# A change to a kernel

A Trainium2 kernel in Tile for eight cores. Each change is traced through the code before it is run; then its result is given, and at the end why.

## The inputs

From the reference program:

~~~python
kernel_name = 'mk_prb_d1_jaxref_r8_52eec8'
~~~

The reference program's inputs, by name, type and shape, before any split over the cores:

~~~text
L0_attn_x: bfloat16 [8, 1024, 128]
L0_attn_W_qkv: bfloat16 [128, 384]
L0_attn_W_o: bfloat16 [128, 128]
L0_ffn_centroids: bfloat16 [8, 128]
L0_ffn_ln_g: bfloat16 [8, 128]
L0_ffn_ln_b: bfloat16 [8, 128]
L0_ffn_w1: bfloat16 [8, 512, 128]
L0_ffn_b1: bfloat16 [8, 512]
L0_ffn_w2: bfloat16 [8, 128, 512]
L0_ffn_b2: bfloat16 [8, 128]
~~~

## The kernel

This version passes the check below.

~~~python
import numpy as np
import ml_dtypes
from contextlib import ExitStack
from concourse import mybir
import concourse.bass as bass
from concourse.libnrt import PhysicalAddress, get_dma_mask_from_physical, logical_to_physical_core_id
BF = mybir.dt.bfloat16
F16 = mybir.dt.float16
F32 = mybir.dt.float32
ALU = mybir.AluOpType
ACT = mybir.ActivationFunctionType
AX = mybir.AxisListType
ET = mybir.EngineType
ALLC = ("core_a", "core_b", "hbm")
EPS = 1e-5
CAP = 64
def input_shard_spec():
    return {
        "L0_attn_x": (ALLC, None, None),
        "L0_ffn_ln_g": (ALLC, None),
        "L0_ffn_ln_b": (ALLC, None),
        "L0_ffn_w1": (ALLC, None, None),
        "L0_ffn_b1": (ALLC, None),
        "L0_ffn_w2": (ALLC, None, None),
    }
def _consts():
    p = np.arange(128)
    tri = (p[:, None] < p[None, :]).astype(np.float64)
    cm = (np.arange(32)[None, :] >= (p % 32)[:, None]).astype(np.float64)
    gm = ((p % 4)[:, None] == (np.arange(32) // 8)[None, :]).astype(np.float64)
    hm = ((p % 4)[:, None] == np.arange(4)[None, :]).astype(np.float64)
    e64 = np.tile(64.0 * np.arange(8), 8)[None, :].repeat(128, 0)
    prio = np.tile(8.0 - np.arange(8), 8)[None, :].repeat(128, 0)
    return np.concatenate([tri, cm, gm, hm, e64, prio], 1).astype(ml_dtypes.bfloat16)
def kernel(tc, ins, outs):
    nc = tc.nc
    out = outs[0]
    V, S, G, T = nc.vector, nc.scalar, nc.gpsimd, nc.tensor
    c2_np = _consts()
    c2_d = nc.inline_tensor(c2_np, name="cst")
    groups = [list(range(8))]
    with ExitStack() as stack:
        sb = stack.enter_context(tc.sbuf_pool(name="sb", bufs=1))
        dp = stack.enter_context(tc.tile_pool(name="dp", bufs=1, space=bass.MemoryType.DRAM))
        psp = stack.enter_context(tc.psum_pool(name="psp", bufs=1))
        def pa(dt=F32, n=512):
            return psp.tile([128, n], dt, name="pa", tag="pa", bufs=5)
        def pf(dt=F32, n=512):
            return psp.tile([128, n], dt, name="pf", tag="pf", bufs=3)
        def sbt(shape, dt, name):
            return sb.tile(shape, dt, name=name)
        wl1 = sbt([128, 8, 512], BF, "wl1")
        wl2 = sbt([128, 8, 512], BF, "wl2")
        land = [sbt([128, 7, 2, 128], BF, f"land{k}") for k in range(4)]
        cc = stack.enter_context(tc.collective(
            replica_groups=groups, shared_outs=[wl1[:], wl2[:]] + [t[:] for t in land], sems=6))
        stack.enter_context(tc.manual_schedule(engines={ET.PE, ET.Activation, ET.DVE, ET.Pool, ET.SP}))
        x = sbt([128, 8, 128], BF, "x")
        xr = ins["L0_attn_x"][0].rearrange("(b p) d -> p b d", p=128)
        wq = sbt([128, 3, 128], BF, "wq")
        cent = sbt([8, 128], BF, "cent")
        w1 = sbt([128, 4, 128], BF, "w1")
        lg = sbt([128, 1], BF, "lg")
        lb = sbt([128, 1], BF, "lb")
        c2 = sbt([128, c2_np.shape[1]], BF, "c2")
        b1 = sbt([1, 512], BF, "b1")
        w2 = sbt([128, 512], BF, "w2")
        b2 = sbt([128, 4, 128], BF, "b2")
        xp = sbt([128, 4, 2, 128], BF, "xp")
        wo = sbt([128, 128], BF, "wo")
        S.preload_act_table_set("natural_log_exp_and_others")
        nc.sync.dma_start(out=x[:, 0:4, :], in_=xr[:, 0:4, :])
        nc.sync.dma_start(out=x[:, 4:8, :], in_=xr[:, 4:8, :])
        nc.sync.dma_start(out=wq[:], in_=ins["L0_attn_W_qkv"][:, :].rearrange("d (t n) -> d t n", t=3))
        nc.sync.dma_start(out=cent[:], in_=ins["L0_ffn_centroids"][:, :])
        nc.sync.dma_start(out=w1[:], in_=ins["L0_ffn_w1"][0].rearrange("(p c) d -> p c d", c=4))
        nc.sync.dma_start(out=lg[:], in_=ins["L0_ffn_ln_g"][:, :].rearrange("o d -> d o"))
        nc.sync.dma_start(out=lb[:], in_=ins["L0_ffn_ln_b"][:, :].rearrange("o d -> d o"))
        nc.sync.dma_start(out=c2[:], in_=c2_d[:, :])
        nc.sync.dma_start(out=b1[:], in_=ins["L0_ffn_b1"][:, :])
        nc.sync.dma_start(out=w2[:], in_=ins["L0_ffn_w2"][0])
        nc.sync.dma_start(out=wo[:], in_=ins["L0_attn_W_o"][:, :])
        b2r = ins["L0_ffn_b2"][:, :].rearrange("(q h) d -> h q d", h=2)
        for h in range(2):
            nc.sync.dma_start(out=b2[64 * h:64 * h + 64], in_=b2r[h:h + 1].broadcast_to([64, 4, 128]))
        nc.sync.dma_start(out=xp[:], in_=ins["L0_attn_x"][0].rearrange("(k p t) d -> p k t d", p=128, t=2))
        tri, cm, gm = c2[:, 0:128], c2[:, 128:160], c2[:, 160:192]
        e64, prio = c2[:, 196:260], c2[:, 260:324]
        ones = sbt([128, 128], BF, "ones")
        V.memset(ones[:], 1.0)
        ident = sbt([128, 128], BF, "ident")
        G.affine_select(out=ident[:], in_=ones[:], pattern=[[-1, 128]], compare_op=ALU.is_equal, fill=0.0, base=0, channel_multiplier=1)
        eps1 = sbt([128, 1], F32, "eps1")
        V.memset(eps1[:], EPS)
        A = sbt([128, 128], BF, "A")
        cen = sbt([128, 128], BF, "cen")
        V.tensor_scalar(cen[:], ident[:], -1.0 / 128, None, ALU.add)
        iot = sbt([128, 512], F16, "iot")
        G.iota(iot[:], pattern=[[1, 512]], base=0, channel_multiplier=0, allow_small_or_imprecise_dtypes=True)
        sidx = sbt([128, 4], F32, "sidx")
        G.iota(sidx[:], pattern=[[128, 4]], base=0, channel_multiplier=1, allow_small_or_imprecise_dtypes=True)
        vm = sbt([128, 3, 8, 128], BF, "vm")
        V.memset(vm[:, 0:2].rearrange("p j b n -> p (j b n)").bitcast(F32), 0.0)
        kx = sbt([128, 32, 4, 32], BF, "kx")
        vx = sbt([128, 32, 128], BF, "vx")
        G.memset(vx[:].rearrange("p c n -> p (c n)").bitcast(F32), 0.0)
        Sf = sbt([128, 32, 128], BF, "Sf")
        G.memset(Sf[:].rearrange("p c n -> p (c n)").bitcast(F32), 0.0)
        xT = sbt([128, 1024], BF, "xT")
        st = sbt([128, 8, 6], F32, "st")
        mv = sbt([128, 8, 2], F32, "mv")
        mu = mv[:, :, 0]
        var = mv[:, :, 1]
        wc = sbt([128, 3, 128], BF, "wc")
        wks = sbt([128, 16], F32, "wks")
        cT = sbt([128, 8], BF, "cT")
        w1t = sbt([128, 512], BF, "w1t")
        h_ps = pf()
        for _ in range(28):
            T.matmul(h_ps[:, 0:80], ones[:], ones[:, 0:80], start=True, stop=True)
        for h in range(2):
            xt_ps = pa(BF, 512)
            for b in range(4):
                T.transpose(xt_ps[:, 128 * b:128 * b + 128], x[:, 4 * h + b, :], ident[:])
            S.copy(xT[:, 512 * h:512 * h + 512], xt_ps[:])
        wk_ps = pf(F32, 128)
        T.matmul(wk_ps[:], cen[:], wq[:, 1, :].rearrange("p (g h e) -> p g e h", g=4, h=4), start=True, stop=True)
        ct_ps = pf(BF, 8)
        T.transpose(ct_ps[:], cent[:], ident[0:8, 0:8])
        wm_ps = pa(F32, 256)
        T.matmul(wm_ps[:, 0:128], cen[:], wq[:, 0, :].rearrange("p (g h e) -> p g e h", g=4, h=4), start=True, stop=True)
        T.matmul(wm_ps[:, 128:256], cen[:], wq[:, 2, :], start=True, stop=True)
        wt_ps = pf(BF, 1024)
        for c in range(4):
            T.transpose(wt_ps[:, 128 * c:128 * c + 128], w1[:, c, :], ident[:])
        def ghe(t):
            return t.rearrange("p (g e h) -> p g h e", g=4, h=4)
        for b in range(6):
            V.bn_stats(st[:, b, :], x[:, b, :])
        V.tensor_reduce(wks[:].rearrange("p (g h) -> p g h", h=4), ghe(wk_ps[:]), axis=AX.X, op=ALU.add)
        V.bn_stats(st[:, 6, :], x[:, 6, :])
        V.tensor_scalar(wks[:], wks[:], 0.125, None, ALU.mult)
        V.bn_stats(st[:, 7, :], x[:, 7, :])
        V.tensor_tensor(wc[:, 0, :].rearrange("p (g e h) -> p g e h", g=4, h=4), wk_ps[:].rearrange("p (g e h) -> p g e h", g=4, h=4),
                        wks[:].rearrange("p (g h) -> p g h", h=4).unsqueeze(2).broadcast_to([128, 4, 8, 4]), ALU.subtract)
        for b in range(8):
            V.bn_aggr(mv[:, b, :], st[:, b, :])
        S.copy(cT[:], ct_ps[:])
        S.copy(wc[:, 1:3, :].rearrange("p t n -> p (t n)"), wm_ps[:])
        S.copy(w1t[:], wt_ps[:, 0:512])
        lnv = sbt([128, 8], F32, "lnv")
        sa = sbt([128, 8, 3], F32, "sa")
        nm1, r1p, r1 = sa[:, :, 0], sa[:, :, 1], sa[:, :, 2]
        al = sbt([128, 8], F32, "al")[:]
        r1sq = sbt([128, 8], F32, "r1sq")
        S.activation(lnv[:], var, ACT.Ln, bias=eps1[:])
        S.activation(r1sq[:], lnv[:], ACT.Exp, scale=-1.0)
        lgf = sbt([128, 1], F32, "lgf")
        G.tensor_copy(lgf[:], lg[:])
        G.tensor_scalar(A[:], ident[:], lgf[:], None, ALU.mult)
        G.tensor_scalar(A[0:1, :], ones[0:1, :], lgf[0:1, :], -1.0, ALU.mult, ALU.mult)
        G.tensor_copy(A[:, 0:1], lb[:])
        hm = sbt([128, 4], F32, "hm")
        G.tensor_copy(hm[:], c2[:, 192:196])
        qT = sbt([128, 1024], BF, "qT")
        v = sbt([128, 8, 128], BF, "v")
        kn = sbt([128, 8, 128], BF, "kn")
        ssq = sbt([128, 128], F32, "ssq")
        sq = sbt([128, 1024], BF, "sq")
        kk_ps = [pa() for _ in range(2)]
        af_ps = pf(F32, 72)
        def kmm(h):
            for b in range(4):
                T.matmul(kk_ps[h][:, 128 * b:128 * b + 128], xT[:, 512 * h + 128 * b:512 * h + 128 * b + 128], wc[:, 0, :], start=True, stop=True)
            S.square(sq[:, 512 * h:512 * h + 512], kk_ps[h][:])
        v_ps = []
        def vmm(h):
            v_ps.append(pa())
            for b in range(4):
                T.matmul(v_ps[h][:, 128 * b:128 * b + 128], xT[:, 512 * h + 128 * b:512 * h + 128 * b + 128], wc[:, 2, :], start=True, stop=True)
        T.matmul(af_ps[:, 64:72], ones[:], cT[:], start=True, stop=True)
        for b in range(8):
            T.matmul(af_ps[:, 8 * b:8 * b + 8], xT[:, 128 * b:128 * b + 128], cT[:], start=True, stop=True)
        kmm(0)
        S.activation(r1, lnv[:], ACT.Exp, scale=-0.5)
        kmm(1)
        vmm(0)
        def e3(t):
            return t.rearrange("p (b e) -> p b e", e=8)
        def be(t):
            return t.unsqueeze(2).broadcast_to([128, 8, 8])
        def h3(t):
            return t.rearrange("p (b h) -> p b h", h=16)
        def bh(t):
            return t.unsqueeze(2).broadcast_to([128, 8, 16])
        vv = sbt([128, 8], F32, "vv")
        r8 = sbt([128, 8], F32, "r8")
        aff = sbt([128, 64], F32, "aff")
        tmp = sbt([128, 64], F32, "tmp")
        mx = sbt([128, 8], F32, "mx")
        eq = sbt([128, 64], F32, "eq")
        m2 = sbt([128, 8], F32, "m2")
        oh = sbt([128, 64], BF, "oh")
        lim = sbt([128, 8], F32, "lim")
        lnv2 = sbt([128, 8], F32, "lnv2")
        r12 = sbt([128, 8], F32, "r12")
        nm2 = sbt([128, 8], F32, "nm2")
        xh = sbt([128, 8, 128], BF, "xh")
        G.memset(xh[:, :, 0:1], 1.0)
        def sumsq(i):
            V.tensor_reduce(ssq[:, 16 * i:16 * i + 16].rearrange("p (g h) -> p g h", h=4), ghe(sq[:, 128 * i:128 * i + 128]), axis=AX.X, op=ALU.add)
        V.tensor_tensor(e3(tmp[:]), af_ps[:, 64:72].unsqueeze(1).broadcast_to([128, 8, 8]), be(mu), ALU.mult)
        V.tensor_tensor(vv[:], var, r1sq[:], ALU.mult)
        V.tensor_tensor(aff[:], af_ps[:, 0:64], tmp[:], ALU.subtract)
        V.tensor_scalar(r8[:], r1sq[:], 0.125, None, ALU.mult)
        V.tensor_reduce(mx[:], e3(aff[:]), axis=AX.X, op=ALU.max)
        sumsq(0)
        V.tensor_tensor(e3(eq[:]), e3(aff[:]), be(mx[:]), ALU.is_equal)
        sumsq(1)
        V.tensor_tensor(eq[:], eq[:], prio, ALU.mult)
        sumsq(2)
        S.activation(lnv2[:], vv[:], ACT.Ln, bias=eps1[:])
        V.tensor_tensor(lnv2[:], lnv2[:], lnv[:], ALU.add)
        V.tensor_reduce(m2[:], e3(eq[:]), axis=AX.X, op=ALU.max)
        V.tensor_tensor(al, mx[:], r1, ALU.mult)
        sumsq(3)
        V.tensor_tensor(e3(oh[:]), e3(eq[:]), be(m2[:]), ALU.is_equal)
        wf_ps = pf()
        T.matmul(wf_ps[:], A[:], w1t[:], start=True, stop=False)
        T.matmul(wf_ps[:], ident[0:1, :], b1[:].rearrange("o (p c) -> o c p", c=4), start=False, stop=True)
        q_ps = [pa() for _ in range(2)]
        def qmm(h):
            T.matmul(q_ps[h][:], wc[:, 1, :], xT[:, 512 * h:512 * h + 512], start=True, stop=True)
        qmm(0)
        cum_ps = pf(F32, 64)
        oh4 = oh[:].rearrange("p (g t e) -> p g t e", t=2, e=8)
        cum4 = cum_ps[:].rearrange("p (g t e) -> p g t e", t=2, e=8)
        T.matmul(cum4[:, :, 0, :], tri, oh4[:, :, 0, :], start=True, stop=False)
        T.matmul(cum4[:, :, 0, :], ones[0:1, :], e64[0:1, 0:32].rearrange("o (g e) -> o g e", e=8), start=False, stop=True)
        T.matmul(cum4[:, :, 1, :], tri, oh4[:, :, 1, :], start=True, stop=False)
        T.matmul(cum4[:, :, 1, :], ones[0:1, :], e64[0:1, 0:32].rearrange("o (g e) -> o g e", e=8), start=False, stop=False)
        T.matmul(cum4[:, :, 1, :], ones[:], oh4[:, :, 0, :], start=False, stop=True)
        sp = sbt([128, 2, 4, 3], F32, "sp")
        alp = sbt([128, 2, 4, 1], F32, "alp")
        xp2 = sbt([128, 4, 2, 128], F32, "xp2")
        def pair(src, dst, n, name):
            bounce = dp.tile([128, 8 * n], F32, name=name)
            nc.sync.dma_start(out=bounce[:], in_=src)
            br = bounce[:].rearrange("(q t) (k h s) -> h q t k s", t=2, h=2, s=n)
            def read():
                for h in range(2):
                    for t in range(2):
                        nc.sync.dma_start(out=dst[64 * h:64 * h + 64, t], in_=br[h, :, t])
            return read
        def xres(k, t, eng=S):
            sc, sh = sp[:, t, k, 1:2], sp[:, t, k, 0:1]
            if eng is S:
                S.activation(xp2[:, k, t, :], xp[:, k, t, :], ACT.Identity, bias=sh, scale=sc)
            else:
                eng.tensor_scalar(xp2[:, k, t, :], xp[:, k, t, :], sc, sh, ALU.mult, ALU.add)
        G.tensor_tensor(nm1, mu, r1, ALU.mult)
        G.tensor_scalar(r1p, r1, 1.0, None, ALU.add)
        G.tensor_scalar(nm1, nm1, -1.0, None, ALU.mult)
        G.memset(vm[:, 2].rearrange("p b n -> p (b n)").bitcast(F32), 0.0)
        G.memset(kx[:, 16:32].rearrange("p c h s -> p (c h s)").bitcast(F32), 0.0)
        sp_read = pair(sa[:].rearrange("p b s -> p (b s)"), sp, 3, "sbounce")
        sumsq(4)
        V.tensor_tensor(tmp[:], oh[:], e64, ALU.mult)
        sumsq(5)
        V.tensor_reduce(lim[:], e3(tmp[:]), axis=AX.X, op=ALU.add)
        S.copy(v[:, 0:4, :].rearrange("p b d -> p (b d)"), v_ps[0][:])
        S.activation(r12[:], lnv2[:], ACT.Exp, scale=-0.5)
        sumsq(6)
        V.tensor_scalar(lim[:], lim[:], CAP - 0.5, None, ALU.add)
        sumsq(7)
        V.scalar_tensor_tensor(nm2[:], mu, -1.0, r12[:], ALU.mult, ALU.mult)
        wp1 = sbt([128, 512], BF, "wp1")
        S.copy(wp1[:], wf_ps[:])
        cc.remote_dma_broadcast_einops(wl1[:], wp1[:], remote_sem=cc.sems[0], repeat="R p f -> S p R f")
        cc.wait_inc(cc.sems[0], 16, acquire=[wl1[:]])
        for b in range(4):
            G.tensor_scalar(xh[:, b, 1:128], x[:, b, 1:128], r12[:, b:b + 1], nm2[:, b:b + 1], ALU.mult, ALU.add)
        S.copy(qT[:, 0:512], q_ps[0][:])
        vmm(1)
        S.copy(v[:, 4:8, :].rearrange("p b d -> p (b d)"), v_ps[1][:])
        for j in range(3):
            nc.sync.dma_start(out=vm[0:32 * j + 32, j, :, :], in_=v[0:32 * j + 32, :, :])
        qmm(1)
        w2t_ps = pf(BF, 1024)
        for c in range(4):
            T.transpose(w2t_ps[:, 128 * c:128 * c + 128], w2[:, c:512:4], ident[:])
        h_ps = pf()
        for _ in range(2):
            T.matmul(h_ps[:], xT[:, 0:128], xT[:, 0:512], start=True, stop=True)
        pos = sbt([128, 8], F32, "pos")
        posh = sbt([128, 8], F16, "posh")
        ovf = sbt([128, 8], BF, "ovf")
        P = sbt([128, 8, 512], BF, "P")
        def knorm(h):
            V.tensor_tensor(
                kn[:, 4 * h:4 * h + 4, :].rearrange("p b (g e h) -> p (b g) e h", g=4, h=4),
                kk_ps[h][:].rearrange("p (x e h) -> p x e h", e=8, h=4),
                ssq[:, 64 * h:64 * h + 64].rearrange("p (x h) -> p x h", h=4).unsqueeze(2).broadcast_to([128, 16, 8, 4]), ALU.mult)
        def onehot(b, eng=V):
            eng.tensor_scalar(P[:, b, :], iot[:], pos[:, b:b + 1], None, ALU.is_equal)
        V.tensor_tensor(tmp[:], cum_ps[:], oh[:], ALU.mult)
        V.tensor_tensor(h3(ssq[:]), h3(ssq[:]), bh(r8[:]), ALU.mult)
        S.activation(ssq[:], ssq[:], ACT.Ln, bias=eps1[:])
        S.activation(ssq[:], ssq[:], ACT.Exp, scale=-0.5)
        S.activation(al, al, ACT.Exp, scale=-1.0)
        V.tensor_reduce(pos[:], e3(tmp[:]), axis=AX.X, op=ALU.add)
        V.tensor_tensor(ovf[:], pos[:], lim[:], ALU.is_ge)
        V.scalar_tensor_tensor(pos[:], ovf[:], 4096.0, pos[:], ALU.mult, ALU.add)
        for b in range(4):
            onehot(b)
        V.tensor_copy(posh[:], pos[:])
        prow = dp.tile([1, 1024], F16, name="prow")
        pb = sbt([128, 1024], F16, "pb")
        nc.sync.dma_start(out=prow[0].rearrange("(b p) -> p b", p=128), in_=posh[:])
        sp_read()
        nc.sync.dma_start(out=pb[:], in_=prow[:].broadcast_to([128, 1024]))
        V.tensor_tensor(h3(ssq[:]), h3(ssq[:]), bh(r1sq[:]), ALU.mult)
        knorm(0)
        knorm(1)
        V.tensor_scalar(al, al, 1.0, None, ALU.add)
        V.reciprocal(al, al)
        wp2 = sbt([128, 512], BF, "wp2")
        S.copy(wp2[:], w2t_ps[:, 0:512])
        for b in range(4, 8):
            G.tensor_scalar(xh[:, b, 1:128], x[:, b, 1:128], r12[:, b:b + 1], nm2[:, b:b + 1], ALU.mult, ALU.add)
        def vexp(i):
            for h in range(4):
                for j in range(4):
                    G.tensor_copy(
                        vx[32 * h:32 * h + 32].rearrange("s (b j) (g h d) -> s j b g h d", j=4, g=4, h=4)[:, j, 4 * i:4 * i + 4, :, h, :],
                        v[32 * j:32 * j + 32, 4 * i:4 * i + 4, :].rearrange("s b (g h d) -> s b g h d", g=4, h=4)[:, :, :, h, :])
        vexp(0)
        cc.remote_dma_broadcast_einops(wl2[:], wp2[:], remote_sem=cc.sems[1], repeat="R p f -> S p R f")
        cc.wait_inc(cc.sems[1], 16, acquire=[wl2[:]])
        cnt = sbt([1, 8], F32, "cnt")
        flag = sbt([1, 1], F32, "flag")
        I32 = mybir.dt.int32
        over = [None]
        def count():
            n_ps = pf(F32, 8)
            T.matmul(n_ps[0:1, :], ones[:, 0:1], ovf[:], start=True, stop=True)
            S.activation(cnt[:], n_ps[0:1, :], ACT.Copy, accum_out=flag[:])
        def load():
            over[0] = nc.values_load(flag[:].bitcast(I32), engines=[ET.PE, ET.Activation, ET.DVE],
                                     skip_runtime_bounds_check_because="only compared with zero")
        PT = sbt([128, 4, 1024], BF, "PT")
        def ptr(h, eng=V):
            for q in range(4):
                eng.tensor_scalar(PT[:, q, 512 * h:512 * h + 512], pb[:, 512 * h:512 * h + 512], sidx[:, q:q + 1], None, ALU.is_equal)
        kT = sbt([128, 1024], BF, "kT")
        def kexp(i):
            if i:
                for h in range(4):
                    nc.sync.dma_start(out=kx[h::4, 16:32, h, :], in_=kT[h::4, 512:1024].rearrange("p (c s) -> p c s", s=32))
                return
            for h in range(4):
                V.tensor_scalar(kx[:, 16 * i:16 * i + 16, h, :], kT[:, 512 * i:512 * i + 512].rearrange("p (c s) -> p c s", s=32), hm[:, h:h + 1], None, ALU.mult)
        def ktr(i):
            kt_ps = pa(BF, 512)
            for b in range(4):
                T.transpose(kt_ps[:, 128 * b:128 * b + 128], kn[:, 4 * i + b, :], ident[:])
            S.copy(kT[:, 512 * i:512 * i + 512], kt_ps[:])
        S.copy(qT[:, 512:1024], q_ps[1][:])
        xs = sbt([128, 8, 4, 64], BF, "xs")
        def dispatch(g):
            xs_ps = pf()
            for t in range(2):
                T.matmul(xs_ps[:], xh[:, 2 * g + t, :], P[:, 2 * g + t, :], start=(t == 0), stop=(t == 1))
            S.copy(xs[:, :, g, :], xs_ps[:].rearrange("p (e s) -> p e s", s=64))
        hT = sbt([128, 2, 8, 4, 128], BF, "hT")
        ys = sbt([128, 2, 2, 4, 128], BF, "ys")
        def up(i, e, eng, bank=pf):
            h_ps = bank()
            for f in range(4):
                T.matmul(h_ps[:, 128 * f:128 * f + 128], wl1[:, e, 128 * f:128 * f + 128],
                         xs[:, e, 2 * i:2 * i + 2, :].rearrange("p g s -> p (g s)"), start=True, stop=True)
            dst = hT[:, i, e, :, :].rearrange("p f s -> p (f s)")
            if eng is S:
                S.activation(dst, h_ps[:], ACT.Relu)
            else:
                V.tensor_scalar(dst, h_ps[:], 0.0, None, ALU.max)
        def down(i, g, mid=None, parts=1):
            n = 4 // parts
            y_ps = [pf(F32, 128 * n) for _ in range(parts)]
            for q in range(4):
                if mid and q == n:
                    mid()
                for f in range(4):
                    for t in range(2):
                        e = 2 * q + t
                        T.matmul(y_ps[q // n][64 * t:64 * t + 64, 128 * (q % n):128 * (q % n) + 128], hT[:, i, e, f, 64 * g:64 * g + 64],
                                 wl2[:, e, 128 * f:128 * f + 128], start=(q % n == 0 and f == 0), stop=(f == 3),
                                 tile_position=(0, 64 * t), skip_group_check=True)
            def fin(p=0):
                q = slice(n * p, n * p + n)
                V.tensor_tensor(ys[:, i, g, q, :], y_ps[p][:].rearrange("p (q d) -> p q d", q=n), b2[:, q, :], ALU.add)
            return fin
        b2w = sbt([1, 8, 128], BF, "b2w")
        nc.sync.dma_start(out=b2w[:], in_=ins["L0_ffn_b2"][:, :].unsqueeze(0))
        mk = sbt([128, 8, 8], F32, "mk")
        mp = sbt([128, 2, 4, 8], F32, "mp")
        xo = sbt([128, 256], BF, "xo")
        ho = sbt([128, 4, 256], BF, "ho")
        identf = sbt([128, 128], F32, "identf")
        def overflow():
            V.tensor_copy(identf[:], ident[:])
            V.tensor_tensor(mk[:], oh[:].rearrange("p (b e) -> p b e", e=8), be(ovf[:]), ALU.mult)
            V.tensor_tensor(mk[:], mk[:], be(al), ALU.mult)
            m_ps = pf(F32, 64)
            for t in range(2):
                for h in range(2):
                    T.matmul(m_ps[64 * h:64 * h + 64, 32 * t:32 * t + 32], identf[:, t::2], mk[:, h::2, :],
                             start=True, stop=True, tile_position=(0, 64 * h))
            V.tensor_copy(mp[:].rearrange("p t k e -> p (t k e)"), m_ps[:])
            for k in range(4):
                xo_ps = pf(BF, 256)
                for t in range(2):
                    T.transpose(xo_ps[:, 128 * t:128 * t + 128], xh[:, 2 * k + t, :], ident[:])
                S.copy(xo[:], xo_ps[:])
                for e in range(8):
                    for i in range(2):
                        o_ps = pf()
                        for f in range(2):
                            c = 256 * i + 128 * f
                            T.matmul(o_ps[:, 256 * f:256 * f + 256], wl1[:, e, c:c + 128], xo[:], start=True, stop=True)
                        S.activation(ho[:, 2 * i:2 * i + 2, :].rearrange("p f s -> p (f s)"), o_ps[:], ACT.Relu)
                    o_ps = pf(F32, 256)
                    for t in range(2):
                        T.matmul(o_ps[:, 128 * t:128 * t + 128], ones[0:1, :], b2w[0:1, e, :], start=True, stop=False)
                        for f in range(4):
                            T.matmul(o_ps[:, 128 * t:128 * t + 128], ho[:, f, t::2], wl2[:, e, 128 * f:128 * f + 128],
                                     start=False, stop=(f == 3))
                    for t in range(2):
                        base = (res if k < 2 else xp2)[:, k, t, :]
                        V.scalar_tensor_tensor(base, o_ps[:, 128 * t:128 * t + 128], mp[:, t, k, e:e + 1], base, ALU.mult, ALU.add)
        sc = sbt([128, 4, 32, 32], BF, "sc")
        sraw = sbt([128, 4, 512], BF, "sraw")
        cm3 = cm.unsqueeze(1).broadcast_to([128, 16, 32])
        def scores(h):
            s_ps = [pa() for _ in range(4)]
            for c in range(16):
                cx = 16 * h + c
                for g in range(4):
                    pr = slice(32 * g, 32 * g + 32)
                    T.matmul(s_ps[g][:, 32 * c:32 * c + 32], kx[pr, cx, :, :].rearrange("p h s -> p (h s)"),
                             qT[pr, 32 * cx:32 * cx + 32], start=True, stop=True, tile_position=(32 * g, 0))
            return s_ps
        def mask_dve(h, g, t):
            V.tensor_tensor(sc[:, g, 16 * h:16 * h + 16, :], t[g][:].rearrange("p (c t) -> p c t", t=32), cm3, ALU.mult)
        def mask_pool(h, g, t):
            S.copy(sraw[:, 2 * h + g, :], t[g][:])
            G.tensor_tensor(sc[:, g, 16 * h:16 * h + 16, :], sraw[:, 2 * h + g, :].rearrange("p (c t) -> p c t", t=32), cm3, ALU.mult)
        yT = sbt([128, 1024], BF, "yT")
        def sfill(h, g, eng):
            pr = slice(32 * g, 32 * g + 32)
            c = slice(16 * h, 16 * h + 16)
            (S.copy if eng is S else nc.sync.dma_start if eng is None else eng.tensor_copy)(Sf[pr, c, 32 * g:32 * g + 32], Sc[pr, c, :])
        def inter(h):
            y_ps = pa()
            for b in range(4):
                for j in range(4):
                    c, n = 4 * b + j, 128 if j == 0 else 32
                    cx = 16 * h + c
                    T.matmul(y_ps[:, 32 * c:32 * c + n], Sf[:, cx, :], qT[:, 32 * cx:32 * cx + n],
                             start=(c == 0), stop=False, skip_group_check=True)
            return y_ps
        def intra(h, y_ps):
            for c in range(16):
                cx = 16 * h + c
                for g in range(4):
                    T.matmul(y_ps[32 * g:32 * g + 32, 32 * c:32 * c + 32], vx[:, cx, 32 * g:32 * g + 32],
                             sc[:, g, cx, :], start=False, stop=True, tile_position=(0, 32 * g), skip_group_check=True)
            S.copy(yT[:, 512 * h:512 * h + 512], y_ps[:])
        res = sbt([128, 4, 2, 128], F32, "res")
        ot = sbt([128, 4, 2, 128], BF, "ot")
        def wout(h):
            a_ps = pa()
            for g in range(2):
                for t in range(2):
                    o = 256 * g + 128 * t
                    c = slice(512 * h + 256 * g + t, 512 * h + 256 * g + 256, 2)
                    T.matmul(a_ps[:, o:o + 128], yT[:, c], wo[:], start=True, stop=True)
            def fin(g):
                for t in range(2):
                    o, k = 256 * g + 128 * t, 2 * h + g
                    V.scalar_tensor_tensor(res[:, k, t, :], a_ps[:, o:o + 128], sp[:, t, k, 2:3], xp2[:, k, t, :], ALU.mult, ALU.add)
            return fin
        def comb(i, g):
            c_ps = pa(F32, 256)
            k = 2 * i + g
            for q in range(4):
                for t in range(2):
                    T.matmul(c_ps[:, 128 * t:128 * t + 128], PT[:, q, 256 * k + t:256 * k + 256:2], ys[:, i, g, q, :],
                             start=(q == 0 and t == 0), stop=(q == 3), skip_group_check=True)
            def fin():
                for t in range(2):
                    V.scalar_tensor_tensor(ot[:, k, t, :], c_ps[:, 128 * t:128 * t + 128], alp[:, t, k], res[:, k, t, :], ALU.mult, ALU.add)
            return fin
        dispatch(0)
        dispatch(1)
        ktr(0)
        count()
        up(0, 0, S)
        up(0, 1, S)
        up(0, 2, S)
        g_ps = [pa() for _ in range(2)]
        for h in range(2):
            gv = g_ps[h][:].rearrange("p (b j n) -> p b j n", j=4, n=32)
            for b in range(4 * h, 4 * h + 4):
                for g in range(4):
                    T.matmul(gv[32 * g:32 * g + 32, b - 4 * h, 1:4, :], kn[:, b, 32 * g:32 * g + 32],
                             vm[:, :, b, 32 * g:32 * g + 32], start=(b == 4 * h), stop=True,
                             tile_position=(0, 32 * g), skip_group_check=True)
            for b in range(4 * h + 3):
                lo = max(b + 1 - 4 * h, 0)
                for g in range(4):
                    T.matmul(gv[32 * g:32 * g + 32, lo:4, 0, :], kn[:, b, 32 * g:32 * g + 32],
                             v[:, b:b + 1, 32 * g:32 * g + 32].broadcast_to([128, 4 - lo, 32]), start=False, stop=True,
                             tile_position=(0, 32 * g), skip_group_check=True)
        onehot(4)
        onehot(5)
        kexp(0)
        ktr(1)
        Sc = sbt([128, 32, 32], BF, "Sc")
        V.memset(Sc[:, 0, :], 0.0)
        V.tensor_tensor(Sc[:, 1:16, :], g_ps[0][:, 32:512].rearrange("p (c n) -> p c n", n=32),
                        gm.unsqueeze(1).broadcast_to([128, 15, 32]), ALU.mult)
        V.tensor_tensor(Sc[:, 16:32, :], g_ps[1][:].rearrange("p (c n) -> p c n", n=32),
                        gm.unsqueeze(1).broadcast_to([128, 16, 32]), ALU.mult)
        up(0, 3, V)
        onehot(6)
        onehot(7)
        kexp(1)
        up(0, 4, S)
        up(0, 5, S)
        t0 = scores(0)
        mask_pool(0, 0, t0)
        mask_pool(0, 1, t0)
        mask_dve(0, 2, t0)
        mask_dve(0, 3, t0)
        load()
        dispatch(2)
        dispatch(3)
        for g in range(4):
            sfill(0, g, V)
        up(0, 6, S)
        up(0, 7, V)
        up(1, 0, S)
        y0 = inter(0)
        intra(0, y0)
        vexp(1)
        up(1, 1, S)
        f = down(0, 0)
        for g in range(4):
            sfill(1, g, None)
        pair(al, alp, 1, "abounce")()
        ptr(0)
        for k in range(2):
            for t in range(2):
                xres(k, t, V)
        w0 = wout(0)
        f()
        up(1, 2, S)
        up(1, 3, S)
        t1 = scores(1)
        mask_pool(1, 0, t1)
        mask_pool(1, 1, t1)
        w0(0)
        w0(1)
        f = down(0, 1)
        mask_dve(1, 2, t1)
        for t in range(2):
            xres(2, t)
        mask_dve(1, 3, t1)
        f()
        def rest():
            up(1, 4, S)
            ca = comb(0, 0)
            ca()
            y1 = inter(1)
            up(1, 5, S)
            cb = comb(0, 1)
            cb()
            up(1, 6, S)
            up(1, 7, S)
            ptr(1)
            intra(1, y1)
            for t in range(2):
                xres(3, t)
            f2 = down(1, 0)
            f2()
            w1 = wout(1)
            w1(0)
            c2 = []
            f3 = down(1, 1, mid=lambda: c2.append(comb(1, 0)), parts=2)
            f3(0)
            c2[0]()
            f3(1)
            w1(1)
            cb = comb(1, 1)
            cb()
        with tc.If(over[0] == 0, preferred_fallthrough_block=True) as cmp:
            rest()
        with cmp.Else():
            overflow()
            rest()
        outr = out.rearrange("r (k p t) d -> k p r t d", p=128, t=2)
        for arm in tc.SwitchCoreId([ET.Pool, ET.SP], n=256):
            rank = arm.logical % 8
            phys = [logical_to_physical_core_id(arm.logical - rank + r, arm.node_id_4, trn_type="TRN2") for r in range(8)]
            if rank:
                dst = PhysicalAddress.from_phys(phys[0], node_id=arm.node_id_4)
                mask = get_dma_mask_from_physical(arm.pa.phys, phys[0])
                for k in range(4):
                    cc.remote_dma(land[k][:, rank - 1], ot[:, k], remote_sem=cc.sems[2 + k],
                                  pid=dst.pnc, routing_id=dst.rid, dma_engine_mask=mask)
            else:
                inc = sum(bin(get_dma_mask_from_physical(p, phys[0])).count("1") for p in phys[1:])
                for k in range(4):
                    nc.sync.dma_start(out=outr[k, :, 0], in_=ot[:, k])
                    cc.wait_inc(cc.sems[2 + k], inc, acquire=[land[k][:]])
                    nc.sync.dma_start(out=outr[k, :, 1:8], in_=land[k][:])
~~~

## The check

Each version is built for the chip and then run in the instruction-level simulator with its race detector on. The run must end, and the outputs must be finite and agree with the reference within bounds. A version can fail by a data race, a semaphore race, a deadlock, NaN or inf, wrong values, a read of memory that it has not written, or a refusal by the build. The simulator fills memory that was never written with NaN and refuses most reads of bytes that still belong to an earlier tile. Tile gives a tile its slot at its first write; tiles of one tag take their slots in the order in which the code first writes them, while other ready work may be reordered; a deadlock over slots is found when the kernel is built.

## Change 1, to the kernel above

~~~diff
--- before.py
+++ after.py
@@ -271,7 +271,7 @@
         S.copy(v[:, 0:4, :].rearrange("p b d -> p (b d)"), v_ps[0][:])
         S.activation(r12[:], lnv2[:], ACT.Exp, scale=-0.5)
         sumsq(6)
-        V.tensor_scalar(lim[:], lim[:], CAP - 0.5, None, ALU.add)
+        V.tensor_scalar(lim[:], lim[:], 24 - 0.5, None, ALU.add)
         sumsq(7)
         V.scalar_tensor_tensor(nm2[:], mu, -1.0, r12[:], ALU.mult, ALU.mult)
         wp1 = sbt([128, 512], BF, "wp1")
~~~

### Trace

1. The diff has one hunk, in the routing section on the Vector queue. `V.tensor_scalar(lim[:], lim[:], CAP - 0.5, None, ALU.add)` becomes the same call with `24 - 0.5`. It touches `lim` ([128, 8] F32) and, through it, `ovf`, `pos`, `posh`, `P`, `pb`, `PT`, `cnt`, `flag` and the branch on `over[0]`. No shape, tag, bank or semaphore changes.

2. Operand check. 23.5 is an fp32 immediate, as 63.5 was, and `lim` is SBUF F32 on Vector. The instruction is legal and its edges are the same: `tensor_reduce(lim...)` before it, `V.tensor_tensor(ovf[:], pos[:], lim[:], ALU.is_ge)` after it.

3. Meaning of the limit. `e64` holds 64·e, so `lim` = 64e + 23.5. `cum_ps` gives 64e plus the earlier tokens of the same expert, where `cum4[:, :, 1, :]` adds the counts of block t=0. A group is thus two blocks, 256 tokens. A token overflows when its index within (group, expert) is 24 or more, against 64 or more before.

4. Does a smaller limit spoil the regular path? `scalar_tensor_tensor(pos, ovf, 4096.0, pos, mult, add)` lifts overflow tokens above 511, so `onehot` and `ptr` match nothing for them. Slots 24 to 63 of each expert have all-zero columns in `P`, so `xs` is zero there. They are still written, since `P` and `xs` are full tiles. `ys` holds finite values there that no `PT` row selects. The slot stride stays 64. The regular path is finite and complete for the tokens it keeps.

5. Is the overflow branch now taken? Eight experts times 24 kept tokens is 192 of 256, so each group has at least 64 overflow tokens whatever the inputs are. `count()` sums `ovf` by a ones matmul into `n_ps`, and `accum_out=flag[:]` is at least 256 in fp32, whose bits are nonzero. `over[0] == 0` is false, so the `cmp.Else()` arm runs `overflow()` and then `rest()`. This is certain.

6. Trace of `overflow()`, its mask first. `mk` = `oh` × `ovf` × `al`, all written earlier. `al` is 1/(1+exp(-z)) after `V.reciprocal(al, al)`. For t=0, h=0 the matmul puts mk[2q, 2k, e] in partition q; for t=1, h=1, mk[2q+1, 2k+1, e] in partition 64+q. That is token 256k + 2p + t, the layout of `xp2` and `res`. The four outputs cover all of `m_ps` [128, 64], and `mp` is fully written.

7. The expert loop. `xo` gets both 128-column halves, `ho` gets i = 0 and 1, and `wl1`, `wl2` were acquired through `cc.wait_inc`. `o_ps` gets a bias matmul with start=True for each t, and each t's group ends before the next begins, so clearing the bank's bits loses nothing. `ho[:, f, t::2]` picks 128 tokens. This closes without a fault.

8. The accumulation targets: `base = (res if k < 2 else xp2)[:, k, t, :]` is both read and written. Who wrote each before the branch?
 - k=0, 1: `w0(0)` and `w0(1)` write `res[:, 0]` and `res[:, 1]`.
 - k=2: `for t in range(2): xres(2, t)` stands between `mask_dve(1, 2, t1)` and `mask_dve(1, 3, t1)`, before the `If`.
 - k=3: the earlier loop is `for k in range(2): ... xres(k, t, V)`, so it covers only 0 and 1. The only write of `xp2[:, 3]` is `xres(3, t)` in `rest()`, after `intra(1, y1)`.

9. Could `xres(3, t)` be hoisted ahead? `rest()` is called after `overflow()` within the Else arm, and instructions in such a block do not mix with those outside. The overlapping bytes also keep read before write in code order. `xp2` has its own name in a bufs=1 pool and no memset. So at k=3, e=0, t=0, the Vector instruction reads 128 F32 columns that nothing has written, which hold NaN.

10. What follows if that read were let through? `xres(3, t)` overwrites `xp2[:, 3]` from `xp`, so the NaN is erased, and so is the expert contribution of the 64 or more overflow tokens of group 3. Their outputs would be finite but wrong.

11. Other places: the landing buffers, remote sends and semaphores see the same `ot` tile and counts. `load()` still precedes the branch. Nothing there moves.

12. Ranking. The branch is certain by pigeonhole, and the read of unwritten `xp2[:, 3]` is the first fault met. NaN on the way is the same event seen by its value, and the lost contributions would come only later. The forecast is a failure by a read of never-written memory.

Verdict before the run: it reads memory that it has not written, or goes out of bounds (chance of passing: 4 in 100).

### Result

The version read memory that it had not written, or went out of bounds.

~~~text
concourse.bass_interp.WorkerFailure: Worker process crashed during simulation: 2 (exit code 1), 3 (exit code 1), 4 (exit code 1), 5 (exit code 1), 6 (exit code 1), 7 (exit code 1), 8 (exit code 1)
Worker 2 raised RuntimeError: Attempt to read data for sbuf tensor xp2_332 (id: 68) accessed memory that's uninitialized
(The other workers' errors are in this exception's `raised`, and on stderr.)
~~~

## Trying a fix

Steps 8 and 9 found this fault: worker 2's `xp2_332` (id 68) is `xp2`, likely its slice `[:, 3]`, read by `overflow()` before `xres(3, t)` in `rest()`. The write must precede the `If`, beside `xres(2, t)`, and must not recur afterwards, as step 10 requires.

~~~diff
--- before.py
+++ after.py
@@ -577,4 +577,5 @@
         for t in range(2):
             xres(2, t)
+            xres(3, t)
         mask_dve(1, 3, t1)
         f()
@@ -591,6 +592,4 @@
             ptr(1)
             intra(1, y1)
-            for t in range(2):
-                xres(3, t)
             f2 = down(1, 0)
             f2()
~~~

All four k of `xp2` are now written before the branch, so every base that `overflow()` adds to is defined, and `w1` carries the additions of k=2 and 3 into `res`. `sp` and `xp` are loaded earlier, and no tile or slot is added. The remaining risk is a numerical or build fault in the overflow path behind the first one; its token order, one-bank groups and weights check out by hand. Chance of passing: 89 in 100.

The patched version passed the check.

The run confirms that with `xres(3, t)` ahead of the branch the check meets no unwritten read and the outputs agree with the reference, so the patched version has no fault left that the check can see; no chip ran it. The patch cures the fault and keeps the 23.5 limit. It gives up the freedom to place that Activation work after `intra(1, y1)`. Neither hunk was run alone. The try says that the write must precede the `If`; that is stricter than needed. By the code, a call inside the `cmp.Else()` arm ahead of `overflow()` would serve that arm too, provided that the `rest()` which follows it does not call `xres(3, t)` again and the other arm keeps its own call. That form was not run.

## Why change 1 failed

The rule is the checker's: a Vector instruction may not read SBUF bytes that nothing has written. `V.scalar_tensor_tensor` takes `base` as input as well as output, so each slice needs a write ahead of the first such instruction on it. Before the change the same lines stood with a limit of 63.5, and their passing is consistent with the `cmp.Else()` arm not being taken. A chip would be harmed too: by the code, a late `xres(3, t)` overwrites the expert terms of group 3, whatever the stale bytes held.

The trace in hindsight. Steps 5, 8 and 9 decided it, and they hold: the count makes the Else arm certain, and the list of writers leaves one slice without a write before the branch. The result bears out that the arm is entered and that the unwritten read comes first.

Step 10's second fault, the erased contribution of group 3, was not run by itself; the patched version lacks it, since the call is gone from `rest()` and the write comes before the branch.

To carry over. When a changed constant makes a previously untaken branch certain, list for every buffer that the branch updates in place, slice by slice, the write that precedes the update, before the branch or inside it, and check that no later write erases the update.
